# A change to a kernel

A Trainium2 kernel in Tile for eight cores. Each change is traced through the code before it is run; then its result is given, and at the end why.

## The inputs

From the reference program:

~~~python
kernel_name = 'mk_adaln_d1_jaxref_r4_8ba7d6'
~~~

The reference program's inputs, by name, type and shape, before any split over the cores:

~~~text
L0_attn_x: bfloat16 [1, 4096, 256]
L0_attn_Wq: bfloat16 [256, 256]
L0_attn_Wk: bfloat16 [256, 256]
L0_attn_Wv: bfloat16 [256, 256]
L0_attn_Wo: bfloat16 [256, 256]
L0_ffn_ln_scale: bfloat16 [256]
L0_ffn_ln_bias: bfloat16 [256]
L0_ffn_attn_w: bfloat16 [256, 256]
L0_ffn_attn_b: bfloat16 [256]
L0_ffn_gate_w: bfloat16 [8, 256]
L0_ffn_w1: bfloat16 [8, 256, 1024]
L0_ffn_b1: bfloat16 [8, 1024]
L0_ffn_w2: bfloat16 [8, 1024, 256]
L0_ffn_b2: bfloat16 [8, 256]
L0_ffn_next_w: bfloat16 [256, 256]
L0_ffn_next_b: bfloat16 [256]
L0_c: bfloat16 [1, 256]
L0_wmod: bfloat16 [256, 1536]
~~~

## The kernel

This version passes the check below.

~~~python
import numpy as np
import ml_dtypes
import concourse.bass as bass
from concourse import mybir
FP32 = mybir.dt.float32
BF16 = mybir.dt.bfloat16
ALU = mybir.AluOpType
ACT = mybir.ActivationFunctionType
ENG = mybir.EngineType
AX = mybir.AxisListType
SHIFT = 48.0
DEN_MAX, DEN_MIN = 1e35, 1e-31
SCALE = 0.25
S, D, H, HD = 4096, 256, 16, 16
def input_shard_spec():
    return {}
def _consts():
    bf = ml_dtypes.bfloat16
    inv = 1.0 / 10000.0 ** (np.arange(0, HD, 2, dtype=np.float64) / HD)
    ang = np.arange(S, dtype=np.float64)[:, None] * inv[None, :]
    cos = np.repeat(np.cos(ang), 2, axis=1).T
    sin = np.repeat(np.sin(ang), 2, axis=1).T
    ktab = np.tile(np.concatenate([cos, sin], 0), (4, 1)).astype(np.float32)
    qtab = np.zeros((8, 128, 2, 512), np.float32)
    for i in range(8):
        qtab[i, :, 0] = np.tile(cos[:, i::8], (8, 1))
        qtab[i, :, 1] = np.tile(sin[:, i::8], (8, 1))
    ident = np.eye(128, dtype=np.float32)
    pk = np.zeros((128, 256), np.float32)
    qa = np.zeros((128, 256), np.float32)
    qb = np.zeros((128, 256), np.float32)
    for g2 in range(2):
        for g in range(4):
            base = g2 * 64 + g * 16
            col = g2 * 128 + g * 32
            for d in range(16):
                pk[base + d, col + d] = 1
                pk[base + d, col + 16 + d] = 1
                qa[base + d, col + d] = 1
                qb[base + d, col + 16 + d] = 1
                if d % 2 == 0:
                    qb[base + d + 1, col + d] = -1
                    qa[base + d + 1, col + 16 + d] = 1
                else:
                    qb[base + d - 1, col + d] = 1
                    qa[base + d - 1, col + 16 + d] = -1
    perm = np.concatenate([pk, qa, qb, ident], 1).astype(bf)
    mA = np.zeros((8, 128, 128), np.float32)
    mI = np.zeros((128, 18), np.float32)
    p = np.arange(128)
    for h in range(2):
        mI[64 * h : 64 * h + 16, 0:16] = np.eye(16)
        mI[64 * h : 64 * h + 32, 16] = 1
        mI[64 * h + 32 : 64 * h + 64, 17] = 1
        for i in range(8):
            for jj in range(16):
                mA[i, 64 * h + jj] = np.where(p > 8 * jj + i, -1e30, 0.0)
    mB = np.zeros((8, 128, 1024), np.float32)
    for i in range(8):
        mB[i] = np.where(np.arange(1024)[None, :] > 8 * p[:, None] + i, -1e30, 0.0)
    ei = np.zeros((128, 2, 128), np.float32)
    for t2 in range(2):
        for e4 in range(4):
            ei[t2 * 4 + e4, t2, e4 * 32 : e4 * 32 + 32] = 1
    return ktab, qtab, perm, mA.astype(bf), mI.astype(bf), mB.astype(bf), ei.astype(bf), ident
def _pack(segs):
    units, cur, room = [], [], 512
    for kt, lo, hi in segs:
        while lo < hi:
            n = min(room, hi - lo)
            cur.append((kt, lo, lo + n))
            lo += n
            room -= n
            if room == 0:
                units.append(cur)
                cur, room = [], 512
    if cur:
        units.append(cur)
    return units
def _cols(kts, lo, hi):
    return [(kt, max(lo, 16 * kt), hi) for kt in kts]
def _last(units):
    last = {}
    for i, unit in enumerate(units):
        for _, lo, hi in unit:
            for t in range(lo // 128, (hi + 127) // 128):
                last[t] = i
    return [[t for t in range(4) if last[t] == i] for i in range(len(units))]
UNITS_A = _pack(_cols(range(32), 0, 512))
UNITS_B = _pack(
    _cols(range(16), 0, 256)
    + _cols(range(24), 256, 384)
    + _cols(
        [28, 0, 1, 2, 3, 4, 25, 31, 5, 6, 7, 26, 30, 8, 9, 10, 27, 29, 11, 12, 13, 24]
        + [14, 15, 16, 17, 18, 19, 20, 21, 22, 23],
        384, 512,
    )
)
def kernel(tc, ins, outs):
    nc = tc.nc
    out = outs[0]
    x = ins["L0_attn_x"][0]
    ktab, qtab, perm, mA, mI, mB, ei, identf = _consts()
    ktab_d = nc.inline_tensor(ktab, name="ktab_c")
    qtab_d = nc.inline_tensor(qtab, name="qtab_c")
    perm_d = nc.inline_tensor(perm, name="perm_c")
    mA_d = nc.inline_tensor(mA, name="mask_a_c")
    mI_d = nc.inline_tensor(mI, name="mask_i_c")
    mB_d = nc.inline_tensor(mB, name="mask_b_c")
    ei_d = nc.inline_tensor(ei, name="ei_c")
    idf_d = nc.inline_tensor(identf, name="identf_c")
    with (
        tc.sbuf_pool(name="const", bufs=1) as cp,
        tc.sbuf_pool(name="work", bufs=2) as wp,
        tc.sbuf_pool(name="pbuf", bufs=8) as pp,
        tc.psum_pool(name="ps_s", bufs=2) as ps_s,
        tc.psum_pool(name="ps_o", bufs=1) as ps_o,
        tc.psum_pool(name="ps_m", bufs=2) as ps_m,
        tc.manual_schedule(engines={ENG.PE, ENG.Activation, ENG.DVE}),
    ):
        early_cm = tc.sbuf_pool(name="early", bufs=1)
        ep = early_cm.__enter__()
        def psm(dt=FP32):
            return ps_m.tile([128, 512 if dt == FP32 else 1024], dt, name="m", tag="m")
        perm_t = cp.tile([128, 896], BF16, name="perm_t")
        nc.sync.dma_start(out=perm_t[:], in_=perm_d[:, :])
        pid = nc.sync.partition_id()
        ident = perm_t[:, 768:896]
        cT = cp.tile([128, 2], BF16, name="cT")
        wk_n = ep.tile([128, 2, 256], BF16, name="wk_n", tag="wkn")
        wq_n = ep.tile([128, 2, 256], BF16, name="wq_n", tag="wqn")
        wv_n = ep.tile([128, 2, 256], BF16, name="wv_n", tag="wvn")
        wmod = ep.tile([128, 2, 1536], BF16, name="wmod")
        x_own = cp.tile([128, 4, 256], BF16, name="x_own")
        qt_t = ep.tile([128, 2, 512], FP32, name="qt_t")
        mA_t = cp.tile([128, 128], BF16, name="mA_t")
        mI_t = cp.tile([128, 18], BF16, name="mI_t")
        ei_t = cp.tile([128, 2, 128], BF16, name="ei_t")
        idf = cp.tile([128, 128], FP32, name="idf")
        w1 = cp.tile([128, 8, 2, 1024], BF16, name="w1")
        b1p = cp.tile([128, 1024], BF16, name="b1p")
        b2p = cp.tile([128, 256], BF16, name="b2p")
        nbp = cp.tile([128, 256], BF16, name="nbp")
        one0 = cp.tile([128, 128], BF16, name="one0")
        lnsc = cp.tile([128, 2], BF16, name="lnsc")
        lnbi = cp.tile([128, 2], BF16, name="lnbi")
        attb = cp.tile([128, 2], BF16, name="attb")
        def ldw(t, name, eng):
            eng.dma_start(out=t[:], in_=ins[name].rearrange("(k p) d -> p k d", p=128))
        xk = ep.tile([128, 4, 256], BF16, name="xk")
        ctk = ep.tile([128, 512], FP32, name="ctk")
        wm = ins["L0_wmod"].rearrange("(k p) d -> p k d", p=128)
        nc.sync.dma_start(
            out=xk[:],
            in_=x.rearrange("(c t p) d -> c p t d", c=8, p=128)[bass.ds(pid, 1)].rearrange("c p t d -> p (c t) d"),
        )
        warm = ep.tile([128, 512], BF16, name="warm")
        nc.vector.memset(warm[:], 0.0)
        wexp = ep.tile([128, 1], FP32, name="wexp")
        nc.scalar.activation(out=wexp[:], in_=warm[:, 0:1], func=ACT.Exp)
        ldw(wk_n, "L0_attn_Wk", nc.scalar)
        nc.scalar.dma_start(out=cT[:], in_=ins["L0_c"][0, :].rearrange("(k p) -> p k", p=128))
        nc.sync.dma_start(out=wmod[:, :, 0:512], in_=wm[:, :, 0:512])
        nc.sync.dma_start(
            out=x_own[:],
            in_=x.rearrange("(t p i) d -> i p t d", i=8, p=128)[bass.ds(pid, 1)].rearrange("i p t d -> p (i t) d"),
        )
        ldw(wq_n, "L0_attn_Wq", nc.sync)
        nc.sync.dma_start(out=ctk[:], in_=ktab_d[:, bass.ds(pid * 512, 512)])
        ldw(wv_n, "L0_attn_Wv", nc.sync)
        nc.sync.dma_start(out=qt_t[:], in_=qtab_d[bass.ds(pid, 1)].rearrange("i p a n -> p (i a) n"))
        nc.sync.dma_start(out=mI_t[:], in_=mI_d[:, :])
        nc.sync.dma_start(out=mA_t[:], in_=mA_d[bass.ds(pid, 1)].rearrange("i p n -> p (i n)"))
        def late_loads():
            nc.sync.dma_start(out=wmod[:, :, 512:1536], in_=wm[:, :, 512:1536])
            nc.sync.dma_start(out=idf[:], in_=idf_d[:, :])
            nc.sync.dma_start(out=ei_t[:], in_=ei_d[:, :, :])
            nc.sync.dma_start(out=b1p[0:8, :], in_=ins["L0_ffn_b1"][:, :])
            nc.sync.dma_start(out=b2p[0:8, :], in_=ins["L0_ffn_b2"][:, :])
            nc.sync.dma_start(out=nbp[0:1, :], in_=ins["L0_ffn_next_b"].rearrange("(o d) -> o d", o=1))
            for t, n in ((lnsc, "L0_ffn_ln_scale"), (lnbi, "L0_ffn_ln_bias"), (attb, "L0_ffn_attn_b")):
                nc.sync.dma_start(out=t[:], in_=ins[n].rearrange("(k p) -> p k", p=128))
        def load_w1():
            for e in range(8):
                nc.vector.memset(w1[:, e, 0, 0:1], 0.0)
                nc.sync.dma_start(out=w1[:, e], in_=ins["L0_ffn_w1"][e].rearrange("(k p) h -> p k h", p=128))
        nhalf = cp.tile([128, 8], FP32, name="nhalf")
        nc.gpsimd.memset(nhalf[:], -0.5)
        onec = cp.tile([128, 1], BF16, name="onec")
        nc.gpsimd.memset(onec[:], 1.0)
        zer = cp.tile([128, 128], BF16, name="zer")
        nc.gpsimd.memset(zer[:], 0.0)
        ex = cp.tile([128, 2], FP32, name="ex")
        sc = cp.tile([128, 2], BF16, name="sc")
        par = cp.tile([128, 2], FP32, name="par")
        modc = cp.tile([128, 4], FP32, name="modc")
        def silu():
            nc.scalar.activation(out=ex[:], in_=cT[:], func=ACT.Exp, scale=-1.0)
            nc.vector.tensor_scalar(out=ex[:], in0=ex[:], scalar1=1.0, scalar2=None, op0=ALU.add)
            nc.vector.reciprocal(out=ex[:], in_=ex[:])
            nc.vector.tensor_mul(sc[:], cT[:], ex[:])
        def mod_cols():
            mps = ps_o.tile([128, 512], FP32, name="mps", tag="ot0")
            for m in range(4):
                for k in range(2):
                    nc.tensor.matmul(
                        mps[:, m : m + 1], lhsT=wmod[:, k, 128 * m : 128 * m + 128], rhs=sc[:, k : k + 1],
                        start=(k == 0), stop=(k == 1),
                    )
            nc.scalar.copy(out=modc[:, 0:2], in_=mps[:, 0:2])
            nc.scalar.activation(out=modc[:, 2:4], in_=mps[:, 2:4], func=ACT.Identity, bias=1.0)
        WK = ep.tile([128, 2, 512], BF16, name="WK")
        WQA = ep.tile([128, 2, 512], BF16, name="WQA")
        WQB = ep.tile([128, 2, 512], BF16, name="WQB")
        WV = ep.tile([128, 2, 256], BF16, name="WV")
        def wprep(dst, src, po, n, banks):
            for dk in range(2):
                for hf in range(2):
                    nc.tensor.matmul(
                        banks[dk][:, hf * n : hf * n + n], lhsT=src[:, hf, 128 * dk : 128 * dk + 128],
                        rhs=perm_t[:, po : po + n], start=True, stop=True,
                    )
            for dk in range(2):
                nc.scalar.copy(out=dst[:, dk, :], in_=banks[dk][:, 0 : 2 * n])
        def sbanks():
            sp = ps_s.tile([128, 2, 512], FP32, name="sp", tag="sp")
            return [sp[:, 0, :], sp[:, 1, :]]
        def rstd(mv, nt, name, pool):
            ve = pool.tile([128, nt], FP32, name="ve_" + name, tag=f"ve{nt}")
            rs = pool.tile([128, nt], FP32, name="rs_" + name, tag=f"rs{nt}")
            nc.vector.tensor_scalar(out=ve[:], in0=mv[:, :, 1], scalar1=1e-5, scalar2=None, op0=ALU.add)
            nc.gpsimd.tensor_tensor(out=rs[:], in0=ve[:], in1=nhalf[:, 0:nt], op=ALU.pow)
            return rs
        Z = {}
        def normed(src, name, key):
            st = wp.tile([128, 4, 6], FP32, name="st_" + name, tag="st4")
            mv = wp.tile([128, 4, 2], FP32, name="mv_" + name, tag="mv4")
            for t in range(2):
                nc.vector.bn_stats(out=st[:, t, :], in_=src[:, t, :])
            yield
            for t in range(2, 4):
                nc.vector.bn_stats(out=st[:, t, :], in_=src[:, t, :])
            for t in range(4):
                nc.vector.bn_aggr(out=mv[:, t, :], in_=st[:, t, :])
            rs = rstd(mv, 4, name, wp)
            yield
            z = ep.tile([128, 4, 256], BF16, name="z_" + name, tag="z4", bufs=3)
            Z[key] = z
            for t in range(4):
                nc.vector.tensor_scalar(
                    out=z[:, t, :], in0=src[:, t, :], scalar1=mv[:, t, 0:1], scalar2=rs[:, t : t + 1],
                    op0=ALU.subtract, op1=ALU.mult,
                )
                if t % 2:
                    yield
        def step(g):
            if g is not None:
                next(g, None)
        hTk = [ep.tile([128, 512], BF16, name=f"hTk{k}") for k in range(2)]
        hTo = [ep.tile([128, 512], BF16, name=f"hTo{k}") for k in range(2)]
        def transp(z, acc=False):
            if acc:
                ps = [ps_o.tile([128, 1024], BF16, name=f"zt{k}", tag=f"ot{k}") for k in range(2)]
            else:
                ps = [psm(BF16) for _ in range(2)]
            for t in range(4):
                for dk in range(2):
                    nc.tensor.transpose(
                        ps[dk][:, t * 128 : t * 128 + 128], z[:, t, 128 * dk : 128 * dk + 128], ident
                    )
            return ps
        def modulate(ps, dst):
            nc.scalar.activation(
                out=dst[0][:], in_=ps[0][:, 0:512], func=ACT.Identity, scale=modc[:, 2:3], bias=modc[:, 0:1]
            )
            nc.vector.tensor_scalar(
                out=dst[1][:], in0=ps[1][:, 0:512], scalar1=modc[:, 3:4], scalar2=modc[:, 1:2], op0=ALU.mult, op1=ALU.add
            )
        KG = [cp.tile([128, 8, 512], BF16, name=f"KG{G}") for G in range(4)]
        VG = [cp.tile([128, 8, 4, 8, 17], BF16, name=f"VG{h}") for h in range(2)]
        KS = [ep.tile([128, 512], BF16, name=f"KS{G}") for G in range(4)]
        VS = [ep.tile([128, 4, 8, 17], BF16, name=f"VS{h}") for h in range(2)]
        QT = [cp.tile([128, 2, 512], BF16, name=f"QT{G}", tag=f"QT{G}") for G in range(4)]
        def kproj(G):
            ps = psm()
            for dk in range(2):
                nc.tensor.matmul(
                    ps[:], lhsT=WK[:, dk, 128 * G : 128 * G + 128], rhs=hTk[dk][:], start=(dk == 0), stop=(dk == 1)
                )
            nc.vector.tensor_tensor(out=KS[G][:], in0=ps[:], in1=ctk[:], op=ALU.mult)
        def vproj(h, act=False):
            ps = psm()
            for t in range(4):
                for dk in range(2):
                    nc.tensor.matmul(
                        ps[:, t * 128 : t * 128 + 128], lhsT=hTk[dk][:, 128 * t : 128 * t + 128],
                        rhs=WV[:, dk, 128 * h : 128 * h + 128], start=(dk == 0), stop=(dk == 1),
                    )
            copy = nc.scalar.copy if act else nc.vector.tensor_copy
            copy(out=VS[h][:, :, :, 0:16], in_=ps[:].rearrange("p (t h d) -> p t h d", t=4, h=8))
        def share(g):
            moves = [(KG[G][:], KS[G][:]) for G in (2 * g, 2 * g + 1)]
            moves.append(
                (VG[g][:].rearrange("p c t h d -> p c (t h d)"), VS[g][:].rearrange("p t h d -> p (t h d)"))
            )
            with tc.collective(
                replica_groups=[list(range(8))], shared_outs=[m[0] for m in moves], sems=len(moves)
            ) as cc:
                incs = [
                    cc.remote_dma_broadcast_einops(dst, src, remote_sem=sem, repeat="R p f -> S p R f")
                    for sem, (dst, src) in zip(cc.sems, moves)
                ]
                for sem, inc, (dst, _) in zip(cc.sems, incs, moves):
                    cc.wait_inc(sem, inc, acquire=[dst])
        def qproj(G):
            ts = []
            for k, w in enumerate((WQA, WQB)):
                ps = psm()
                for dk in range(2):
                    nc.tensor.matmul(
                        ps[:], lhsT=w[:, dk, 128 * G : 128 * G + 128], rhs=hTo[dk][:], start=(dk == 0), stop=(dk == 1)
                    )
                tt = ep.tile([128, 512], FP32, name="tq", tag=f"tq{k}")
                nc.vector.tensor_tensor(out=tt[:], in0=ps[:], in1=qt_t[:, k, :], op=ALU.mult)
                ts.append(tt)
                yield
            tq = ep.tile([128, 512], BF16, name="tqs", tag="tqs")
            nc.vector.tensor_tensor(out=tq[:], in0=ts[0][:], in1=ts[1][:], op=ALU.add)
            for k in range(2):
                nc.vector.tensor_scalar(
                    out=QT[G][:, k, :], in0=tq[:], scalar1=par[:, k : k + 1], scalar2=None, op0=ALU.mult
                )
            yield
        for h in range(2):
            nc.gpsimd.memset(VS[h][:, :, :, 16:17], 1.0)
        nk, no = normed(xk, "xk", "k"), normed(x_own, "own", "own")
        def warm_up(n):
            ps = ps_s.tile([128, 2, 512], FP32, name="sp", tag="sp")
            for _ in range(n):
                nc.tensor.matmul(ps[:, 0, :], lhsT=warm[:, 0:128], rhs=warm[:], start=True, stop=True)
        warm_up(6)
        wprep(WK, wk_n, 0, 256, sbanks())
        warm_up(4)
        step(nk)
        step(nk)
        silu()
        step(nk)
        step(nk)
        mod_cols()
        wprep(WQA, wq_n, 256, 256, sbanks())
        warm_up(3)
        zk = transp(Z["k"])
        step(no)
        modulate(zk, hTk)
        step(no)
        wprep(WQB, wq_n, 512, 256, sbanks())
        kproj(0)
        step(no)
        step(no)
        kproj(1)
        warm_up(3)
        modulate(transp(Z["own"], acc=True), hTo)
        nc.vector.tensor_copy(out=par[:], in_=mI_t[:, 16:18])
        for _ in qproj(0):
            pass
        wprep(WV, wv_n, 768, 128, sbanks())
        vproj(0, act=True)
        q1 = qproj(1)
        next(q1)
        share(0)
        for t in (b1p, b2p, nbp, one0):
            nc.gpsimd.memset(t[:], 0.0)
        nc.gpsimd.memset(one0[0:1, :], 1.0)
        late_loads()
        GA = cp.tile([128, 256], FP32, name="GA")
        SB = cp.tile([128, 256], FP32, name="SB")
        CB1 = cp.tile([128, 256], FP32, name="CB1")
        GB = cp.tile([128, 256], FP32, name="GB")
        WOP = cp.tile([128, 2, 256], BF16, name="WOP")
        WA = cp.tile([128, 2, 256], BF16, name="WA")
        WN = cp.tile([128, 2, 256], BF16, name="WN")
        def bg_mod():
            scb = ep.tile([128, 2, 128], BF16, name="scb")
            nc.vector.tensor_copy(out=scb[:], in_=sc[:].unsqueeze(2).to_broadcast([128, 2, 128]))
            tmp = ep.tile([128, 2, 256], FP32, name="gtmp", tag="tq1")
            for i, (d0, d1) in enumerate(((GA, SB), (CB1, GB))):
                ps = psm()
                for k in range(2):
                    nc.tensor.matmul(
                        ps[:], lhsT=scb[:, k, :], rhs=wmod[:, k, 512 + 512 * i : 1024 + 512 * i],
                        start=(k == 0), stop=(k == 1),
                    )
                for j, d in enumerate((d0, d1)):
                    src = ps[:, 256 * j : 256 * j + 256]
                    if d is SB:
                        nc.vector.tensor_copy(out=d[:], in_=src)
                    elif d is CB1:
                        nc.vector.tensor_scalar(out=d[:], in0=src, scalar1=1.0, scalar2=None, op0=ALU.add)
                    else:
                        nc.vector.tensor_scalar(
                            out=tmp[:, 0, :], in0=src, scalar1=0.0, scalar2=2.0, op0=ALU.is_ge, op1=ALU.mult
                        )
                        nc.vector.tensor_scalar(
                            out=tmp[:, 1, :], in0=src, scalar1=-1.0, scalar2=None, op0=ALU.mult
                        )
                        nc.vector.tensor_tensor(out=tmp[:, 1, :], in0=tmp[:, 1, :], in1=src, op=ALU.max)
                        nc.vector.tensor_scalar(
                            out=tmp[:, 1, :], in0=tmp[:, 1, :], scalar1=0.25, scalar2=None, op0=ALU.max
                        )
                        nc.vector.scalar_tensor_tensor(
                            out=d[:], in0=tmp[:, 0, :], scalar=-1.0, in1=tmp[:, 1, :], op0=ALU.add, op1=ALU.mult
                        )
                yield
        def bg_wt(dst, src, gain):
            ps = psm(BF16)
            for k in range(2):
                for hf in range(2):
                    nc.tensor.transpose(
                        ps[:, k * 256 + hf * 128 : k * 256 + hf * 128 + 128], src[:, hf, 128 * k : 128 * k + 128], ident
                    )
            for k in range(2):
                if gain is None:
                    nc.vector.tensor_copy(out=dst[:, k, :], in_=ps[:, 256 * k : 256 * k + 256])
                else:
                    nc.vector.tensor_tensor(out=dst[:, k, :], in0=ps[:, 256 * k : 256 * k + 256], in1=gain[:], op=ALU.mult)
            yield
        attb32 = cp.tile([128, 2], FP32, name="attb32")
        lnsc32 = cp.tile([128, 2], FP32, name="lnsc32")
        avg = cp.tile([128, 128], BF16, name="avg")
        nc.gpsimd.memset(avg[:], 1.0 / 256)
        def bg_wa(src):
            nc.vector.tensor_copy(out=lnsc32[:], in_=lnsc[:])
            nc.vector.tensor_copy(out=attb32[:], in_=attb[:])
            ps = psm(BF16)
            for k in range(2):
                for hf in range(2):
                    nc.tensor.transpose(
                        ps[:, k * 256 + hf * 128 : k * 256 + hf * 128 + 128], src[:, hf, 128 * k : 128 * k + 128], ident
                    )
            wt = ep.tile([128, 2, 256], BF16, name="wa_t", tag="tqs")
            nc.vector.tensor_copy(out=wt[:].rearrange("p k n -> p (k n)"), in_=ps[:, 0:512])
            ws = ep.tile([128, 2, 256], BF16, name="wa_s", tag="tq0")
            for k in range(2):
                nc.vector.tensor_scalar(
                    out=ws[:, k, :], in0=wt[:, k, :], scalar1=lnsc32[:, k : k + 1], scalar2=None, op0=ALU.mult
                )
            yield
            pm = psm()
            for k in range(2):
                nc.tensor.matmul(pm[:, 0:256], lhsT=avg[:], rhs=ws[:, k, :], start=(k == 0), stop=(k == 1))
            for m in range(2):
                for k in range(2):
                    nc.tensor.matmul(
                        pm[:, 256 + m : 257 + m], lhsT=wt[:, k, 128 * m : 128 * m + 128], rhs=lnbi[:, k : k + 1],
                        start=(k == 0), stop=(k == 1),
                    )
            for k in range(2):
                nc.vector.tensor_tensor(out=WA[:, k, :], in0=ws[:, k, :], in1=pm[:, 0:256], op=ALU.subtract)
            nc.vector.tensor_tensor(out=attb32[:], in0=attb32[:], in1=pm[:, 256:258], op=ALU.add)
            yield
        def bg_all():
            kproj(2)
            yield
            kproj(3)
            yield
            vproj(1)
            share(1)
            load_w1()
            wo_n = ep.tile([128, 2, 256], BF16, name="wo_n", tag="wkn")
            wa_n = ep.tile([128, 2, 256], BF16, name="wa_n", tag="wqn")
            wn_n = ep.tile([128, 2, 256], BF16, name="wn_n", tag="wvn")
            ldw(wo_n, "L0_attn_Wo", nc.sync)
            ldw(wa_n, "L0_ffn_attn_w", nc.sync)
            ldw(wn_n, "L0_ffn_next_w", nc.sync)
            yield
            for G in (2, 3):
                yield from qproj(G)
            yield from bg_mod()
            yield from bg_wt(WOP, wo_n, GA)
            yield from bg_wa(wa_n)
            yield from bg_wt(WN, wn_n, None)
        def to_late():
            early_cm.__exit__(None, None, None)
            late_cm = tc.sbuf_pool(name="late", bufs=1, reuse_waits="tile")
            lp = late_cm.__enter__()
            late.append(late_cm)
            late.append(lp)
            w2 = lp.tile([128, 8, 8, 256], BF16, name="w2")
            late.append(w2)
            for e in range(8):
                nc.sync.dma_start(out=w2[:, e], in_=ins["L0_ffn_w2"][e].rearrange("(k p) d -> p k d", p=128))
            ready.append(1)
        late = []
        ready = []
        OD = [cp.tile([128, 512], FP32, name=f"OD{G}", tag=f"OD{G}") for G in range(4)]
        bgq = []
        clock = [0]
        HEAVY = 101
        def add_bg(g):
            bgq.append([clock[0] + 1, g, False])
        def bg(heavy=True):
            for ent in bgq:
                if ent[0] <= clock[0] and (heavy or not ent[2]):
                    try:
                        d = next(ent[1]) or 0
                        ent[2] = d >= 100
                        ent[0] = clock[0] + d % 100
                        return True
                    except StopIteration:
                        bgq.remove(ent)
                        return bg(heavy)
            return False
        def scores(unit, G, pr, done):
            sp = ps_s.tile([128, 2, 512], FP32, name="sp", tag="sp")
            off = 0
            offs = []
            for kt, lo, hi in unit:
                n = hi - lo
                c, kk = kt // 4, kt % 4
                diag = lo == 16 * kt
                for hh in range(2):
                    r = slice(64 * hh, 64 * hh + 64)
                    nc.tensor.matmul(
                        sp[:, hh, off : off + n], lhsT=KG[G][r, c, 128 * kk : 128 * kk + 128], rhs=QT[G][r, pr, lo:hi],
                        start=True, stop=not diag, skip_group_check=True,
                    )
                if diag:
                    for hh in range(2):
                        r = slice(64 * hh, 64 * hh + 64)
                        nc.tensor.matmul(
                            sp[:, hh, off : off + 16], lhsT=mA_t[r, :], rhs=mI_t[r, 0:16],
                            start=False, stop=True, skip_group_check=True,
                        )
                offs.append((kt, off, lo, hi))
                off += n
            pt = pp.tile([128, 2, 512], BF16, name="pt", tag="pt")
            nc.scalar.activation(out=pt[:, :, 0:off], in_=sp[:, :, 0:off], func=ACT.Exp, scale=SCALE, bias=-SHIFT)
            return (G, pr, offs, pt, done)
        def pv(ot, item):
            for n_i in range(len(item[0][2])):
                for G, pr, offs, pt, done in item:
                    kt, off, lo, hi = offs[n_i]
                    c, kk = kt // 4, kt % 4
                    for hh in range(2):
                        g = pr + 2 * hh
                        nc.tensor.matmul(
                            ot[G][32 * g : 32 * g + 17, lo:hi], lhsT=VG[G // 2][:, c, kk, 4 * (G % 2) + g, :],
                            rhs=pt[:, hh, off : off + hi - lo], start=False, stop=bool(done), skip_group_check=True,
                        )
        OT = {}
        pend = []
        def flush(hook):
            it = pend.pop(0)
            G = it[0][0]
            if G not in OT:
                OT[G] = ps_o.tile([128, 512], FP32, name=f"ot{G}", tag=f"ot{G % 2}")
                nc.tensor.matmul(
                    OT[G][:], lhsT=zer[:], rhs=QT[0][:, 0, :], start=True, stop=False, skip_group_check=True
                )
            pv(OT, it)
            done = it[0][4]
            if len(done) == 4:
                nc.vector.tensor_copy(out=OD[G][:], in_=OT[G][:])
            else:
                for t in done:
                    nc.vector.tensor_copy(out=OD[G][:, 128 * t : 128 * t + 128], in_=OT[G][:, 128 * t : 128 * t + 128])
                    hook(G, t)
        def run_pass(units, groups, rate, hook, acc=0.0):
            for unit, done in zip(units, _last(units)):
                for G in groups:
                    clock[0] += 1
                    a = scores(unit, G, 0, done)
                    while len(pend) >= (2 if clock[0] > 6 else 3):
                        flush(hook)
                    for _ in q1:
                        pass
                    acc += rate
                    if acc >= 2:
                        bg(False)
                    b = scores(unit, G, 1, done)
                    if acc >= 1:
                        acc = min(acc, 2) - 1
                        bg()
                    pend.append([a, b])
        add_bg(bg_all())
        run_pass(UNITS_A, (0, 1), 0.55, lambda G, t: None, acc=-2.0)
        X2 = [cp.tile([128, 256], FP32, name=f"X2_{t}", tag=f"X2_{t}") for t in range(4)]
        XA = [[cp.tile([128, 128], BF16, name=f"XA_{t}_{k}") for k in range(2)] for t in range(4)]
        lim = cp.tile([128, 8], FP32, name="lim")
        def post(t, fast=False):
            pt = psm()
            for G in range(4):
                nc.tensor.transpose(pt[:, 128 * G : 128 * G + 128], OD[G][:, 128 * t : 128 * t + 128], idf[:])
            ov = pt[:].rearrange("p (h d) -> p h d", d=32)
            rec = wp.tile([128, 16], FP32, name="rec")
            nc.vector.tensor_scalar(
                out=rec[:], in0=ov[:, :, 16], scalar1=DEN_MIN, scalar2=DEN_MAX, op0=ALU.max, op1=ALU.min
            )
            nc.vector.reciprocal(out=rec[:], in_=rec[:])
            on = wp.tile([128, 16, 16], BF16, name="on")
            nc.vector.tensor_tensor(
                out=on[:], in0=ov[:, :, 0:16], in1=rec[:].unsqueeze(2).to_broadcast([128, 16, 16]), op=ALU.mult
            )
            nc.vector.tensor_reduce(out=lim[:, t : t + 1], in_=ov[:, :, 16], axis=AX.X, op=ALU.max)
            nc.vector.tensor_reduce(out=lim[:, 4 + t : 5 + t], in_=ov[:, :, 16], axis=AX.X, op=ALU.min)
            yield 2
            yield from post_rest(t, on, fast)
        def post_rest(t, on, fast):
            p2 = psm(BF16)
            onf = on[:].rearrange("p h d -> p (h d)")
            for k in range(2):
                nc.tensor.transpose(p2[:, 128 * k : 128 * k + 128], onf[:, 128 * k : 128 * k + 128], ident)
            onT = wp.tile([128, 256], BF16, name="onT")
            nc.vector.tensor_copy(out=onT[:], in_=p2[:, 0:256])
            yield 1
            p3 = psm()
            for k in range(2):
                nc.tensor.matmul(
                    p3[:, 0:256], lhsT=onT[:, 128 * k : 128 * k + 128], rhs=WOP[:, k, :], start=(k == 0), stop=(k == 1)
                )
            nc.vector.tensor_tensor(out=X2[t][:], in0=p3[:, 0:256], in1=x_own[:, t, :], op=ALU.add)
            st = wp.tile([128, 6], FP32, name="st1", tag="st1")
            mv = wp.tile([128, 1, 2], FP32, name="mv1", tag="mv1")
            nc.vector.bn_stats(out=st[:], in_=X2[t][:])
            nc.vector.bn_aggr(out=mv[:, 0, :], in_=st[:])
            rs = rstd(mv, 1, f"a{t}", wp)
            y = wp.tile([128, 256], FP32, name="y")
            nc.vector.scalar_tensor_tensor(
                out=y[:], in0=X2[t][:], scalar=mv[:, 0, 0:1], in1=CB1[:], op0=ALU.subtract, op1=ALU.mult
            )
            flb = wp.tile([128, 256], BF16, name="flb")
            nc.vector.scalar_tensor_tensor(
                out=flb[:], in0=y[:], scalar=rs[:, 0:1], in1=SB[:], op0=ALU.mult, op1=ALU.add
            )
            st2 = wp.tile([128, 6], FP32, name="st2", tag="st1")
            mv2 = wp.tile([128, 1, 2], FP32, name="mv2", tag="mv1")
            nc.vector.bn_stats(out=st2[:], in_=flb[:])
            nc.vector.bn_aggr(out=mv2[:, 0, :], in_=st2[:])
            rs2 = rstd(mv2, 1, f"b{t}", wp)
            yield 2
            p4 = psm(BF16)
            for k in range(2):
                nc.tensor.transpose(p4[:, 128 * k : 128 * k + 128], flb[:, 128 * k : 128 * k + 128], ident)
            flT = wp.tile([128, 256], BF16, name="flT")
            if fast:
                nc.scalar.copy(out=flT[:], in_=p4[:, 0:256])
            else:
                nc.vector.tensor_copy(out=flT[:], in_=p4[:, 0:256])
            yield 1
            p5 = psm()
            for k in range(2):
                nc.tensor.matmul(
                    p5[:, 0:256], lhsT=flT[:, 128 * k : 128 * k + 128], rhs=WA[:, k, :], start=(k == 0), stop=(k == 1)
                )
            xa = wp.tile([128, 256], BF16, name="xa")
            nc.vector.scalar_tensor_tensor(
                out=xa[:], in0=p5[:, 0:256], scalar=rs2[:, 0:1], in1=flb[:], op0=ALU.mult, op1=ALU.add
            )
            yield 1
            p6 = [psm(BF16) for _ in range(2)]
            for k in range(2):
                nc.tensor.transpose(p6[k][:, 0:128], xa[:, 128 * k : 128 * k + 128], ident)
            for m in range(2):
                if fast and m == 0:
                    nc.scalar.activation(
                        out=XA[t][m][:], in_=p6[m][:, 0:128], func=ACT.Identity,
                        bias=attb32[:, m : m + 1],
                    )
                else:
                    nc.vector.tensor_scalar(
                        out=XA[t][m][:], in0=p6[m][:, 0:128], scalar1=attb32[:, m : m + 1],
                        scalar2=None, op0=ALU.add,
                    )
            yield HEAVY
        posts = []
        HP = [None] * 4
        def ffn1_mm(t, mh, o_all, ms=range(4)):
            e0 = 4 * (t % 2)
            for mm in ms:
                m = mh * 4 + mm
                o = o_all[:, 128 * mm : 128 * mm + 128]
                nc.tensor.matmul(
                    o, lhsT=b1p[:, 128 * m : 128 * m + 128], rhs=ei_t[:, t % 2, :], start=True, stop=False,
                    skip_group_check=True,
                )
                for e in range(4):
                    for k in range(2):
                        nc.tensor.matmul(
                            o[:, 32 * e : 32 * e + 32], lhsT=w1[:, e0 + e, k, 128 * m : 128 * m + 128],
                            rhs=XA[t][k][:, 32 * e : 32 * e + 32], start=False, stop=(k == 1), skip_group_check=True,
                        )
        def pre_ffn(t):
            yield from post(t)
            while not ready:
                yield 1
            HP[t] = late[1].tile([128, 2, 512], FP32, name=f"HP{t}", tag=f"HP{t}")
            for mh in range(2):
                for ms in ((0, 1), (2, 3)):
                    if (t, mh, ms) == (2, 1, (2, 3)):
                        return
                    ps = psm()
                    ffn1_mm(t, mh, ps, ms)
                    nc.vector.tensor_copy(
                        out=HP[t][:, mh, 128 * ms[0] : 128 * ms[0] + 256], in_=ps[:, 128 * ms[0] : 128 * ms[0] + 256]
                    )
                    yield HEAVY + (t < 2)
        def hook(G, t):
            if G == 3:
                g = pre_ffn(t) if t < 3 else post(t, fast=True)
                if t < 3:
                    add_bg(g)
                posts.append(g)
        while bgq:
            bg()
        to_late()
        run_pass(UNITS_B, (2, 3), 2.0, hook)
        while pend:
            flush(hook)
        late_cm, lp, w2 = late
        obA = lp.tile([128, 272], BF16, name="obA")
        ob = [obA[:, 0:256]] + [lp.tile([128, 256], BF16, name=f"ob{t}", tag=f"ob{t}")[:] for t in (1, 2, 3)]
        evA = lp.tile([128, 8, 272], BF16, name="evA")
        def ffn(t, lp=lp, w2=w2, ob=ob, act=False, spare=None, direct=False):
            hg = lp.tile([128, 8, 128], BF16, name="hg", tag="hg", bufs=3)
            e0 = 4 * (t % 2)
            hv = hg[:].rearrange("p m n -> p (m n)")
            def bank(dt=FP32, half=0):
                if spare is not None and dt == FP32:
                    return spare[:, 256 * half : 256 * half + 256]
                return ps_o.tile([128, 512 if dt == FP32 else 1024], dt, name="ox", tag=f"ot{t % 2}")
            if spare is not None:
                src = [HP[t][:, 0, :], HP[t][:, 1, 0:256], spare[:, 256:512]]
                ffn1_mm(t, 1, spare, (2, 3))
                yield
            elif HP[t] is not None:
                src = [HP[t][:, mh, :] for mh in range(2)]
            else:
                sp = ps_s.tile([128, 2, 512], FP32, name="sp", tag="sp")
                src = [sp[:, 0, :], psm()[:]]
                ffn1_mm(t, 0, src[0])
                yield
            for mh in range(2):
                nc.scalar.activation(
                    out=hv[:, 512 * mh : 512 * mh + (512 if len(src) == 2 or mh == 0 else 256)], in_=src[mh], func=ACT.Gelu
                )
                if len(src) == 3 and mh == 1:
                    nc.scalar.activation(out=hv[:, 768:1024], in_=src[2], func=ACT.Gelu)
                yield
                if HP[t] is None and mh == 0:
                    ffn1_mm(t, 1, src[1])
                    yield
            p6 = bank()
            copy = nc.scalar.copy if act else nc.vector.tensor_copy
            eoT = wp.tile([128, 256], BF16, name="eoT")
            for k in range(2 if direct else 0):
                nc.tensor.matmul(
                    p6[:, 128 * k : 128 * k + 128], lhsT=b2p[:, 128 * k : 128 * k + 128], rhs=ei_t[:, t % 2, :],
                    start=(k == 0), stop=False, skip_group_check=True,
                )
            if not direct:
                nc.tensor.matmul(
                    p6[:, 0:256], lhsT=ei_t[:, t % 2, :], rhs=b2p[:], start=True, stop=False, skip_group_check=True
                )
            yield
            for ms in (range(3), range(3, 5), range(5, 8)):
                for m in ms:
                    for e in range(4):
                        hge = hg[:, m, 32 * e : 32 * e + 32]
                        for k in range(2 if direct else 0):
                            nc.tensor.matmul(
                                p6[:, 128 * k + 32 * e : 128 * k + 32 * e + 32],
                                lhsT=w2[:, e0 + e, m, 128 * k : 128 * k + 128], rhs=hge,
                                start=False, stop=(m == 7), skip_group_check=True,
                            )
                        if not direct:
                            nc.tensor.matmul(
                                p6[32 * e : 32 * e + 32, 0:256], lhsT=hge, rhs=w2[:, e0 + e, m, :],
                                start=False, stop=(m == 7), skip_group_check=True,
                            )
                if ms[0] < 5:
                    yield
            if direct:
                copy(out=eoT[:], in_=p6[:, 0:256])
            else:
                eo = wp.tile([128, 256], BF16, name="eo")
                copy(out=eo[:], in_=p6[:, 0:256])
                yield
                p7 = bank(BF16)
                for k in range(2):
                    nc.tensor.transpose(p7[:, 128 * k : 128 * k + 128], eo[:, 128 * k : 128 * k + 128], ident)
                copy(out=eoT[:], in_=p7[:, 0:256])
            yield
            p8 = bank(half=1)
            nc.tensor.matmul(p8[:, 0:256], lhsT=one0[:], rhs=nbp[:], start=True, stop=False)
            for k in range(2):
                nc.tensor.matmul(
                    p8[:, 0:256], lhsT=eoT[:, 128 * k : 128 * k + 128], rhs=WN[:, k, :], start=False, stop=(k == 1)
                )
            ge = wp.tile([128, 256], FP32, name="ge")
            nc.scalar.activation(out=ge[:], in_=p8[:, 0:256], func=ACT.Gelu)
            yield
            nc.vector.tensor_tensor(out=ge[:], in0=ge[:], in1=GB[:], op=ALU.mult)
            yield
            nc.vector.tensor_tensor(out=ob[t], in0=ge[:], in1=X2[t][:], op=ALU.add)
            yield
        def gather(*moves, late=()):
            with tc.collective(
                replica_groups=[list(range(8))], shared_outs=[m[0] for m in moves], sems=len(moves)
            ) as cc:
                incs = [
                    cc.remote_dma_broadcast_einops(dst, src, remote_sem=sem, repeat="R p f -> S p R f")
                    for sem, (dst, src, _) in zip(cc.sems, moves)
                ]
                for sem, inc, (dst, _, _) in zip(cc.sems, incs, moves):
                    cc.wait_inc(sem, inc, acquire=[dst])
            for _, _, rows in moves:
                for t, e in rows:
                    (nc.scalar if t in late else nc.sync).dma_start(
                        out=out[0, 1024 * t : 1024 * t + 1024, :].rearrange("(p i) d -> p i d", i=8), in_=e
                    )
        def drain(n):
            while bgq and n:
                clock[0] += 4
                bg()
                n -= 1
        def unsafe_columns():
            u = wp.tile([128, 8], FP32, name="unsafe")
            nc.gpsimd.tensor_scalar(out=u[:, 0:4], in0=lim[:, 0:4], scalar1=DEN_MAX, scalar2=None, op0=ALU.is_gt)
            nc.gpsimd.tensor_scalar(out=u[:, 4:8], in0=lim[:, 4:8], scalar1=DEN_MIN, scalar2=None, op0=ALU.is_lt)
            nc.gpsimd.tensor_copy(out=obA[:, 256:264], in_=u[:])
            nc.gpsimd.tensor_copy(out=obA[:, 264:272], in_=u[:])
        def unsafe_sum():
            ub = wp.tile([128, 1], BF16, name="ub")
            ui = wp.tile([1, 1], mybir.dt.int32, name="ui")
            nc.vector.tensor_reduce(out=ub[:], in_=evA[:, :, 256:272], axis=AX.XY, op=ALU.max)
            pu = psm()
            nc.tensor.matmul(pu[0:1, 0:1], lhsT=ub[:], rhs=onec[:], start=True, stop=True)
            nc.vector.tensor_scalar(out=ui[:], in0=pu[0:1, 0:1], scalar1=1.0, scalar2=None, op0=ALU.min)
            return ui
        dm = ps_s.tile([128, 2, 512], FP32, name="sp", tag="sp")
        def keep_warm(n):
            for _ in range(n):
                nc.tensor.matmul(
                    dm[:, 0, :], lhsT=zer[:], rhs=QT[0][:, 0, :], start=True, stop=True, skip_group_check=True
                )
        p3 = posts[3]
        f0, f1 = [ffn(t, act=True) for t in range(2)]
        f2 = ffn(2, act=True, spare=dm[:, 1, :])
        f3 = ffn(3, act=True, direct=True)
        def go(*gens):
            for g in gens:
                next(g, None)
        keep_warm(1)
        go(p3)
        drain(100)
        go(f0, f0, f1, f1)
        go(f0, f2, f0)
        go(p3)
        go(f2, f0)
        go(p3)
        go(f0)
        unsafe_columns()
        go(f2)
        go(f1, f1, f1, f0, f1)
        go(f0)
        go(p3)
        go(f2, f1, f2)
        go(f0, f0)
        go(p3)
        go(f1, f2, f1)
        go(p3)
        go(f2)
        go(f3, f3)
        go(f1, f2)
        go(f3, f3, f3, f2, f2)
        go(f2, f3, f3, f3, f3, f3, f3)
        ev = [evA[:, :, 0:256]]
        ev += [lp.tile([128, 8, 256], BF16, name=f"ev{t}", tag=g)[:] for t, g in ((1, "ev1"), (2, "HP0"), (3, "HP1"))]
        gather(
            (evA[:], obA[:], [(0, ev[0])]), *((ev[t], ob[t], [(t, ev[t])]) for t in (1, 2, 3)), late=(2,)
        )
        ui = unsafe_sum()
        unsafe = nc.values_load(ui[0:1, 0:1], min_val=0, max_val=1)
        late_cm.__exit__(None, None, None)
        with tc.If(unsafe > 0), tc.sbuf_pool(name="exact", bufs=1) as xp:
            w2x = xp.tile([128, 8, 8, 256], BF16, name="w2x")
            for e in range(8):
                nc.sync.dma_start(out=w2x[:, e], in_=ins["L0_ffn_w2"][e].rearrange("(k p) d -> p k d", p=128))
            mB_t = xp.tile([128, 2, 512], BF16, name="mB_t")
            nc.sync.dma_start(
                out=mB_t[:], in_=mB_d[bass.ds(pid, 1)].rearrange("i p (a n) -> p (i a) n", a=2)
            )
            def exact_heads(t):
                onx = xp.tile([128, 16, 16], BF16, name="onx", tag="onx", bufs=2)
                for h in range(16):
                    G, g = divmod(h, 4)
                    r = slice(64 * (g // 2), 64 * (g // 2) + 64)
                    lq = QT[G][r, g % 2, 128 * t : 128 * t + 128]
                    mx = xp.tile([128, 4], FP32, name="mx", tag="mx", bufs=2)
                    nm = xp.tile([128, 1], FP32, name="nm", tag="nm", bufs=2)
                    def masked(j):
                        sp = ps_s.tile([128, 2, 512], FP32, name="sp", tag="sp")
                        for k in range(2):
                            nc.tensor.matmul(
                                sp[:, k, :], lhsT=lq, rhs=KG[G][r, 2 * j + k, :], start=True, stop=True,
                                skip_group_check=True,
                            )
                        if j < t:
                            return sp
                        sm = xp.tile([128, 2, 512], FP32, name="sm", tag="sm", bufs=2)
                        nc.vector.tensor_tensor(out=sm[:], in0=sp[:], in1=mB_t[:], op=ALU.add)
                        return sm
                    for j in range(t + 1):
                        nc.vector.tensor_reduce(out=mx[:, j : j + 1], in_=masked(j)[:], axis=AX.XY, op=ALU.max)
                    nc.vector.tensor_reduce(out=nm[:], in_=mx[:, 0 : t + 1], axis=AX.X, op=ALU.max)
                    nc.vector.tensor_scalar(out=nm[:], in0=nm[:], scalar1=-SCALE, scalar2=None, op0=ALU.mult)
                    po = ps_o.tile([128, 512], FP32, name="pox", tag=f"ot{h % 2}")
                    for j in range(t + 1):
                        pe = pp.tile([128, 2, 512], BF16, name="pt", tag="pt")
                        nc.scalar.activation(out=pe[:], in_=masked(j)[:], func=ACT.Exp, scale=SCALE, bias=nm[:, 0:1])
                        pf = pe[:].rearrange("p a n -> p (a n)")
                        pst_ = psm(BF16)
                        for m in range(8):
                            nc.tensor.transpose(
                                pst_[:, 128 * m : 128 * m + 128], pf[:, 128 * m : 128 * m + 128], ident
                            )
                        pT = pp.tile([128, 2, 512], BF16, name="pt", tag="pt")
                        nc.vector.tensor_copy(out=pT[:].rearrange("p a n -> p (a n)"), in_=pst_[:])
                        for m in range(8):
                            nc.tensor.matmul(
                                po[:, 0:17], lhsT=pT[:, m // 4, 128 * (m % 4) : 128 * (m % 4) + 128],
                                rhs=VG[h // 8][:, 2 * j + m // 4, m % 4, h % 8, :], start=(j == 0 and m == 0),
                                stop=(j == t and m == 7),
                            )
                    rx = xp.tile([128, 1], FP32, name="rx", tag="rx", bufs=2)
                    nc.vector.reciprocal(out=rx[:], in_=po[:, 16:17])
                    nc.vector.tensor_scalar(
                        out=onx[:, h, :], in0=po[:, 0:16], scalar1=rx[:, 0:1], scalar2=None, op0=ALU.mult
                    )
                return onx
            for t in range(4):
                HP[t] = None
                for _ in post_rest(t, exact_heads(t), False):
                    pass
                obx = xp.tile([128, 256], BF16, name="obx", tag="obx", bufs=2)
                evx = xp.tile([128, 8, 256], BF16, name="evx", tag="evx", bufs=2)
                for _ in ffn(t, lp=xp, w2=w2x, ob={t: obx[:]}):
                    pass
                gather((evx[:], obx[:], [(t, evx[:])]))
~~~

## The check

Each version is built for the chip and then run in the instruction-level simulator with its race detector on. The run must end, and the outputs must be finite and agree with the reference within bounds. A version can fail by a data race, a semaphore race, a deadlock, NaN or inf, wrong values, a read of memory that it has not written, or a refusal by the build. The simulator fills memory that was never written with NaN and refuses most reads of bytes that still belong to an earlier tile. Tile gives a tile its slot at its first write; tiles of one tag take their slots in the order in which the code first writes them, while other ready work may be reordered; a deadlock over slots is found when the kernel is built.

## Change 1, to the kernel above

~~~diff
--- before.py
+++ after.py
@@ -545,7 +545,8 @@
                         g = pr + 2 * hh
                         nc.tensor.matmul(
                             ot[G][32 * g : 32 * g + 17, lo:hi], lhsT=VG[G // 2][:, c, kk, 4 * (G % 2) + g, :],
-                            rhs=pt[:, hh, off : off + hi - lo], start=False, stop=bool(done), skip_group_check=True,
+                            rhs=pt[:, hh, off : off + hi - lo], start=(G >= 2 and kt == lo == 0), stop=bool(done),
+                            skip_group_check=True,
                         )
         OT = {}
         pend = []
@@ -554,9 +555,10 @@
             G = it[0][0]
             if G not in OT:
                 OT[G] = ps_o.tile([128, 512], FP32, name=f"ot{G}", tag=f"ot{G % 2}")
-                nc.tensor.matmul(
-                    OT[G][:], lhsT=zer[:], rhs=QT[0][:, 0, :], start=True, stop=False, skip_group_check=True
-                )
+                if G < 2:
+                    nc.tensor.matmul(
+                        OT[G][:], lhsT=zer[:], rhs=QT[0][:, 0, :], start=True, stop=False, skip_group_check=True
+                    )
             pv(OT, it)
             done = it[0][4]
             if len(done) == 4:
~~~

### Trace

1. The diff, in order.
- Hunk 1, in `pv`: `start=False` becomes `start=(G >= 2 and kt == lo == 0)`. It touches the accumulator `ot[G]`, rows `32*g : 32*g+17`, columns `lo:hi`, one PSUM bank under tag `ot0` or `ot1`.
- Hunk 2, in `flush`: the opening matmul `OT[G][:]` with `lhsT=zer[:]` and `start=True` now runs only for `G < 2`. For G = 2 and 3 no instruction writes the whole [128, 512] tile.

2. Where does the new start flag become true? `UNITS_B` begins with `_cols(range(16), 0, 256)`: (0,0,256), (1,16,256), (2,32,256), and so on. `_pack` fills 512: 256 + 240 = 496, room 16. Unit 0 is therefore (0,0,256), (1,16,256), (2,32,48). Only its first entry has `kt == lo == 0`. The later kt = 0 segments start at lo = 256 and at a lo of 384 or more. So the flag is true only in unit 0.

3. Can one start erase another head's sum? At n_i = 0, `pv` runs pr 0 with hh 0, 1 (g = 0, 2), then pr 1 (g = 1, 3). Each output starts at partition 32g with 17 rows, so each sits in one quadrant. The Trainium skill's PSUM page gives the zero region of a `first_mm` matmul as the bank times the quadrants written. The four starts clear four different quadrants, once each, and TensorE matmuls complete in program order. Nothing accumulated is lost.

4. Are columns outside 0:256 correct without a start of their own? The start clears the bits of the whole 2 KiB bank in its quadrant. A later matmul without start overwrites where the bit is clear. Columns 256:384 first come from kt 0 and are overwritten. For 384:512 the first entry is kt 28 with lo = max(384, 448) = 448, so 448:512 is overwritten by it; kt 0 then overwrites 384:448 and adds to 448:512. Element by element, rows 0 to 16 of every quadrant hold the right sums.

5. Groups 0 and 1 use `UNITS_A`, where (0,0,512) has `kt == lo == 0`, but `G >= 2` is false there, and the zero matmul still opens the bank. Unchanged.

6. What else did the removed matmul write? With `lhsT=zer[:]` of [128,128] and a 512-column moving operand it wrote all 128 partitions. The PV matmuls use `VG[...][:, c, kk, 4*(G%2)+g, :]`, 17 columns, so they write partitions 0–16, 32–48, 64–80 and 96–112. Partitions 17–31, 49–63, 81–95 and 113–127 of `OT[2]` and `OT[3]`, 60 rows in all, now have no writer. Clearing or setting written bits stores no data in those rows.

7. Does anything read them? In `flush`: `nc.vector.tensor_copy(out=OD[G][:, 128*t : 128*t+128], in_=OT[G][:, 128*t : 128*t+128])`, all 128 partitions. For the first trip: kt 0..6 occupy 256+240+224+208+192+176+160 = 1456 columns, and kt 7 (112:256) is split at 1536 into 112:192 and 192:256. Tile 0's last unit is therefore index 2, and `done` is [0] there. After that flush for G = 2, the copy reads columns 0:128 of 128 rows, 60 of them unwritten. The same happens for t = 1, 2, 3 and for G = 3.

8. What do those bytes hold? Tag `ot0` with bufs=1 previously held `mps`, `zt0` and `OT[0]`; `OT[2]` takes that slot at its first write. Rows 17–31 still carry the zeros `OT[0]` got from its own zero matmul, yet they belong to the earlier tile. `post` later uses only `ov[:, :, 0:16]` and `ov[:, :, 16]`, so the values would never matter arithmetically. The read itself is nevertheless one that the check refuses.

9. Does something break sooner? The new flag adds no operand. The DVE copies out of `OT[0]` are full-tile reads that precede the slot's reuse, and Tile's release of the slot still orders the first write of `OT[2]` behind them. No semaphore or slot cycle is changed.

10. Weighing: the accumulation rewrite holds up, but the whole-partition read of `OT[2]` in the first `done` flush of pass B covers rows that no instruction of that tile writes. It is met on every schedule, before any output. The forecast is a refused read of another tile's bytes.

Verdict before the run: it reads memory that it has not written, or goes out of bounds (chance of passing: 4 in 100).

### Result

The version read memory that it had not written, or went out of bounds.

~~~text
concourse.bass_interp.WorkerFailure: Worker process crashed during simulation: 1 (exit code 1), 2 (exit code 1), 3 (exit code 1), 4 (exit code 1), 5 (exit code 1), 6 (exit code 1), 7 (exit code 1), 8 (exit code 1)
Worker 1 raised RuntimeError: Attempt to read data for psum tensor ot2_1859 (id: 109) accessed memory that's potentially conflicting with
- ot0_464 (line 557, id: 28)
(The other workers' errors are in this exception's `raised`, and on stderr.)
~~~

## Trying a fix

Steps 6 and 7 found it: the full-partition copy into `OD[G]` reads `ot2_1859`, where 60 rows still belong to an earlier tile, printed as `ot0_464`. Every row needs a write. Filling the tile once also serves the `post` transposes of `OD[G]`.

~~~diff
--- before.py
+++ after.py
@@ -556,5 +556,7 @@
             if G not in OT:
                 OT[G] = ps_o.tile([128, 512], FP32, name=f"ot{G}", tag=f"ot{G % 2}")
-                if G < 2:
+                if G >= 2:
+                    nc.vector.memset(OT[G][:], 0.0)
+                else:
                     nc.tensor.matmul(
                         OT[G][:], lhsT=zer[:], rhs=QT[0][:, 0, :], start=True, stop=False, skip_group_check=True
~~~

The memset writes all 128 rows of `OT[2]` and `OT[3]`, so both are owned in full before the first PV matmul. It leaves the written bits alone; the four starts clear them, and adding to zero or overwriting gives the same sum. The new risk is a VectorE write at each slot's first use: it waits for the copies out of `OT[0]` and `OT[1]`, which stand earlier in VectorE's order, so no cycle is seen. A pass is likely. Chance of passing: 91 in 100.

The patched version passed the check.

The run confirms that the refused read is gone and that the outputs agree; the patched version was not run on a chip. The patch cures the fault: `nc.vector.memset(OT[G][:], 0.0)` writes all 128 partitions. It gives up part of the change, since each of the two tiles again gets a full-tile fill, now on VectorE, and its first PV matmul waits for it.

## Why change 1 failed

The deciding rule is the check's own: most reads of bytes that still belong to an earlier tile are refused, this `tensor_copy` among them, whatever the bytes hold and whether or not the values matter later. Before the change the opening matmul on `zer` gave `OT[2]` and `OT[3]` a write on every partition, so the full-height copies in `flush` were safe.

A chip would likely be unharmed (not run). The gap rows physically hold the zeros left by `OT[0]` and `OT[1]`, the transposes carry them only into columns 17 to 31 of each 32, and `post` reads `ov[:, :, 0:16]` and `ov[:, :, 16]`. The new starts also clear each quadrant's written bits, as the PSUM page describes.

The trace in hindsight. The forecast was right, by the right cause. Steps 6 and 7 decided it. Recounted: the six segments after kt 0's 256 give 240+224+208+192+176+160 = 1200, in all 1456; kt 7 has 144 columns, 80 of them before 1536, so 112:192 in unit 2. Tile 0's last unit is index 2, as step 7 says. Step 2's 256 + 240 = 496 with room 16 also holds.

One detail of step 9 is false, without effect on the forecast: the copies out of `OT[0]` are not full-tile reads. In `UNITS_A` tile 0 ends in unit 6 and tile 3 in unit 16, so `len(done) == 4` never holds, and each copy reads 128 columns of all 128 partitions. The four together cover the tile and still precede the slot's reuse.

The result settles step 8's question of ownership: the rows count as the earlier tile's although they hold zeros. The failing run stopped at the read and settles neither step 3 nor step 4. The patched version keeps the starts and agrees with the reference, which bears out step 3: no start erased another head's sum. It does not test step 4's claim that a first matmul without start overwrites, because over the memset's zeros a first matmul without start gives the same sum whether its written bit is clear or set.

To carry over. When an initialising matmul that covers a whole PSUM tile is dropped because later starts make the sums right, compare the partitions and columns the remaining matmuls write with those the evacuating copy reads, gap rows included.
